# A change to a kernel

A Trainium2 kernel in raw Bass. Each change is traced through the code before it is run; then its result is given, and at the end why.

## The inputs

From the reference program:

~~~python
kernel_name = 'mk_adaln_ffn_d1_seqx_r2_61f93a'
_drawn_inputs = setup_inputs
def setup_inputs(seed: int=0):
    np.random.seed(seed)
    _w = jnp.asarray
    def _rec_inputs():
        import jax
        import jax.numpy as jnp
        _rk = jax.random.key(seed)
        x = -7.109e-05 + 0.9999 * jax.random.normal(jax.random.fold_in(_rk, 1), (8, 512, 2048), jnp.float32)
        _lenS = 512 - jax.random.randint(jax.random.fold_in(_rk, 7), (8,), 0, max(1, 512 // 4) + 1, jnp.int32)
        _lenS2 = 512 - jax.random.randint(jax.random.fold_in(_rk, 8), (8,), 0, max(1, 512 // 4) + 1, jnp.int32)
        itok_B_4_50 = jax.random.randint(jax.random.fold_in(_rk, 11), (8,), 4, 51, jnp.int32)
        return (x, itok_B_4_50)
    x, itok_B_4_50 = _rec_inputs()
    def _L0_cond_setup():
        import jax, jax.numpy as jnp
        import numpy as np
        RANK = 16
        ALPHA = 16.0
        SCALING = ALPHA / RANK
        key = jax.random.key(seed)
        k1, k2, k3, k4 = jax.random.split(key, 4)
        batch, n_tok, d_in, d_out, n_adapters, rank = (8, 1024, 2048, 2048, 64, RANK)
        x = jax.random.normal(k1, (batch, n_tok, d_in), dtype=jnp.float32)
        A = jax.random.normal(k2, (n_adapters, d_out, rank), dtype=jnp.float32) * 0.02
        B = jax.random.normal(k3, (n_adapters, rank, d_in), dtype=jnp.float32)
        adapter_ids = jax.random.randint(k4, (batch,), 0, n_adapters, dtype=jnp.int32)
        return {'x': x, 'A': A, 'B': B, 'adapter_ids': adapter_ids}
    _L0_cond_all = _L0_cond_setup()
    _L0_cond_in = {k: v for k, v in _L0_cond_all.items() if k in ('A', 'B')}
    del _L0_cond_all
    def _L0_ffn_setup():
        import jax, jax.numpy as jnp
        import numpy as np
        BATCH, TOK, DIM, OUT = (4, 1024, 2048, 2048)
        E, R, TOP_K = (8, 16, 2)
        SCALING = 16.0 / R
        key = jax.random.key(seed)
        ks = jax.random.split(key, 6)
        return {'x': jax.random.normal(ks[0], (BATCH, TOK, DIM), dtype=jnp.float32), 'W_base': jax.random.normal(ks[1], (OUT, DIM), dtype=jnp.float32) / np.sqrt(DIM), 'b_base': jax.random.normal(ks[2], (OUT,), dtype=jnp.float32) * 0.01, 'W_gate': jax.random.normal(ks[3], (E, DIM), dtype=jnp.float32) * 0.01, 'A': jax.random.normal(ks[4], (E, R, DIM), dtype=jnp.float32) / np.sqrt(DIM), 'B': jax.random.normal(ks[5], (OUT, OUT // OUT * R * 0 + R), dtype=jnp.float32)[None].repeat(E, 0) * 0.0 + jax.random.normal(ks[5], (E, OUT, R), dtype=jnp.float32) * 0.02}
    _L0_ffn_all = _L0_ffn_setup()
    _L0_ffn_in = {k: v for k, v in _L0_ffn_all.items() if k in ('W_base', 'b_base', 'W_gate', 'A', 'B')}
    del _L0_ffn_all
    return {'x': x, 'itok_B_4_50': itok_B_4_50, 'L0_cond_A': _L0_cond_in['A'], 'L0_cond_B': _L0_cond_in['B'], 'L0_ffn_W_base': _L0_ffn_in['W_base'], 'L0_ffn_b_base': _L0_ffn_in['b_base'], 'L0_ffn_W_gate': _L0_ffn_in['W_gate'], 'L0_ffn_A': _L0_ffn_in['A'], 'L0_ffn_B': _L0_ffn_in['B']}
def setup_inputs(seed=0):
    import zlib
    import numpy as np
    out = dict(_drawn_inputs(seed))
    spreads = {}
    factors = {'L0_ffn_b_base': 8.0}
    for name, (base, spread) in spreads.items():
        noise = np.random.default_rng([zlib.crc32(name.encode()), seed]).standard_normal(out[name].shape)
        drawn = base * np.exp(spread * noise) if base else spread * noise
        out[name] = jnp.asarray(drawn.astype(out[name].dtype))
    for name, factor in factors.items():
        out[name] = (out[name] * factor).astype(out[name].dtype)
    return out
~~~

## The kernel

This version passes the check below.

~~~python
from contextlib import ExitStack
import concourse.bass as bass
from concourse import mybir
F32 = mybir.dt.float32
BF16 = mybir.dt.bfloat16
I32 = mybir.dt.int32
ALU = mybir.AluOpType
ACT = mybir.ActivationFunctionType
AX_X = mybir.AxisListType.X
P = 128
BATCH, TOK, DIM = 8, 512, 2048
RANK = 16
EXPERTS = 8
CH = DIM // P
QUARTERS = 4
QW = DIM // QUARTERS
QC = CH // QUARTERS
SLOTS = 4
ROUNDS = BATCH // SLOTS
STRIPS = 4
SUB = TOK // P
OUT_BANKS = 4
PARTS = 3
HOLD = RANK + EXPERTS
def adaln_ffn_kernel(nc, xT, ids, A, B, WT, bias, WgT, AeT, BeT, fold, spread, block8, rank_desc, ident, out):
    with ExitStack() as ctx:
        def sb(name, shape, dt):
            return ctx.enter_context(nc.sbuf_tensor(name, shape, dt))
        def ps(name, shape):
            return ctx.enter_context(nc.psum_tensor(name, shape, F32))
        def sem(name):
            return ctx.enter_context(nc.semaphore(name))
        x_sb = sb("x_sb", [P, SLOTS, CH, TOK], F32)
        w_ring = x_sb[:, SLOTS - 1, :, :].rearrange("p (s c) n -> p s c n", s=QUARTERS)
        aeT_sb = x_sb[:, SLOTS - 2, 0:QC, :].rearrange("p c n -> p (c n)").rearrange(
            "p (c n) -> p c n", c=CH)
        early = x_sb[:, SLOTS - 2, QC:3 * QC, :].rearrange("p c n -> p (c n)")
        a_raw = early[:, 0:DIM].rearrange("p (b c r) -> p b c r", b=BATCH, c=CH)
        own_sb = early[:, DIM:DIM + BATCH * P].rearrange("p (b k r) -> p b k r", b=BATCH, r=RANK)
        a_m1 = sb("a_m1", [P, DIM], F32)
        a_sb = a_m1[:, :].rearrange("p (c b r) -> p c b r", c=CH, b=BATCH)
        a_cols = a_m1[:, :].rearrange("p (c k) -> p c k", c=CH)
        m0_sb = sb("m0_sb", [P, DIM], F32)
        m_sb = [m0_sb, a_m1]
        b_raw = sb("b_raw", [P, SLOTS, CH, RANK], F32)
        b_sb = sb("b_sb", [P, SLOTS, CH, 2, RANK], F32)
        be_sb = sb("be_sb", [P, DIM], F32)
        wg_sb = sb("wg_sb", [P, CH, EXPERTS], F32)
        bias_sb = sb("bias_sb", [P, CH], F32)
        ids_sb = sb("ids_sb", [1, BATCH], I32)
        g_parts = sb("g_parts", [P, PARTS, DIM], BF16)
        g_rest = sb("g_rest", [P, 2, QW], F32)
        g_stack = sb("g_stack", [PARTS * RANK, 2, DIM], BF16)
        lg_sb = sb("lg_sb", [P, HOLD], F32)
        head_sb = sb("head_sb", [P, BATCH, HOLD], F32)
        h_sb = sb("h_sb", [P, BATCH, RANK], F32)
        hd_sb = sb("hd_sb", [P, 2, EXPERTS, RANK], F32)
        fold_sb = sb("fold_sb", [PARTS * RANK, P], BF16)
        block8_sb = sb("block8_sb", [P, EXPERTS, RANK], F32)
        desc_sb = sb("desc_sb", [P, SUB, EXPERTS], F32)
        ident_sb = sb("ident_sb", [P, P], F32)
        bx_sb = sb("bx_sb", [P, TOK], F32)
        hold_sb = sb("hold_sb", [P, SUB, HOLD], F32)
        z_sb = sb("z_sb", [P, SUB, EXPERTS, RANK], F32)
        zt_sb = sb("zt_sb", [P, 2, TOK], F32)
        e_a = sb("e_a", [P, SUB, EXPERTS], F32)
        e_b = sb("e_b", [P, SUB, EXPERTS], F32)
        e_c = sb("e_c", [P, SUB, EXPERTS], F32)
        e_d = sb("e_d", [P, SUB, EXPERTS], F32)
        col = sb("col", [P, 8, SUB], F32)
        out_ps = [ps(f"out_ps{i}", [P, TOK]) for i in range(OUT_BANKS)]
        m_ps = [ps(f"m_ps{i}", [P, QW]) for i in range(2)]
        bx_ps = ps("bx_ps", [P, TOK])
        tok_ps = ps("tok_ps", [P, TOK])
        hold_ps = tok_ps[:, 0:SUB * HOLD].rearrange("p (s h) -> p s h", s=SUB)
        head_ps = tok_ps[:, 0:BATCH * HOLD].rearrange("p (b h) -> p b h", b=BATCH)
        ids_loaded = sem("ids_loaded")
        a_loaded = sem("a_loaded")
        be_loaded = sem("be_loaded")
        ae_loaded = sem("ae_loaded")
        consts_loaded = sem("consts_loaded")
        b_loaded = [sem(f"b_loaded{i}") for i in range(SLOTS)]
        a_packed = sem("a_packed")
        own_ready = sem("own_ready")
        b_ready = sem("b_ready")
        w_loaded = [sem(f"w_loaded{i}") for i in range(QUARTERS)]
        w_used = sem("w_used")
        x_loaded = [sem(f"x_loaded{i}") for i in range(SLOTS)]
        x_stored = [sem(f"x_stored{i}") for i in range(SLOTS)]
        h_done = sem("h_done")
        lg_done = sem("lg_done")
        head_done = sem("head_done")
        ps_read = sem("ps_read")
        g_part1 = sem("g_part1")
        g_part2 = sem("g_part2")
        g_part3 = sem("g_part3")
        g_stacked = [sem(f"g_stacked{i}") for i in range(2)]
        hd_ready = sem("hd_ready")
        bx_done = sem("bx_done")
        bx_ready = sem("bx_ready")
        hold_done = sem("hold_done")
        step = sem("step")
        shifted = sem("shifted")
        exp_ready = sem("exp_ready")
        route_ready = sem("route_ready")
        z_ready = sem("z_ready")
        zt_done = sem("zt_done")
        zt_ready = sem("zt_ready")
        m_done = sem("m_done")
        m_ready = sem("m_ready")
        out_done = sem("out_done")
        out_ready = sem("out_ready")
        N_CONSTS = 7
        block = ctx.enter_context(nc.Block())
        @block.sync
        def _(sp):
            sp.dma_start(ids_sb[:, :], ids).then_inc(ids_loaded, 16)
            sp.wait_ge(ids_loaded, 16)
            which = [sp.value_load(ids_sb[0:1, b:b + 1], min_val=0, max_val=A.shape[0] - 1) for b in range(BATCH)]
            for b in range(BATCH):
                sp.dma_start(a_raw[:, b:b + 1, :, :], A[bass.ds(which[b], 1)].rearrange("a p c r -> p a c r")).then_inc(a_loaded, 16)
            sp.dma_start(aeT_sb, AeT).then_inc(ae_loaded, 16)
            def load_w(q, s):
                sp.dma_start(w_ring[:, s, :, :], WT[q, s]).then_inc(w_loaded[s], 16)
            def load_x(b, s):
                sp.dma_start(b_raw[:, s:s + 1, :, :], B[bass.ds(which[b], 1)].rearrange("a p c r -> p a c r")).then_inc(b_loaded[s], 16)
                for q in range(QUARTERS):
                    sp.dma_start(x_sb[:, s, q * QC:(q + 1) * QC, :], xT[b, q]).then_inc(x_loaded[s], 16)
            for s in range(QUARTERS):
                load_w(0, s)
            with sp.Fori(1, QUARTERS) as q:
                for s in range(QUARTERS):
                    sp.wait_ge(w_used, q * QUARTERS + (s + 1 - QUARTERS))
                    sp.dma_start(w_ring[:, s, :, :], WT[bass.ds(q, 1), s].rearrange("a p c n -> p (a c) n")).then_inc(w_loaded[s], 16)
            sp.dma_start(be_sb[:, :], BeT).then_inc(be_loaded, 16)
            load_x(0, 0)
            load_x(1, 1)
            sp.wait_ge(head_done, 1)
            load_x(2, 2)
            sp.wait_ge(w_used, QUARTERS * QUARTERS)
            load_x(3, 3)
            def store(b, s):
                for q in range(QUARTERS):
                    sp.wait_ge(out_ready, b * CH + (q + 1) * QC)
                    sp.dma_start(out[b, q], x_sb[:, s, q * QC:(q + 1) * QC, :]).then_inc(x_stored[s], 16)
            for s in range(SLOTS):
                store(s, s)
                if s > 0:
                    sp.wait_ge(x_stored[s - 1], 16 * QUARTERS)
                    load_x(SLOTS + s - 1, s - 1)
            sp.wait_ge(x_stored[SLOTS - 1], 16 * QUARTERS)
            load_x(BATCH - 1, SLOTS - 1)
            for s in range(SLOTS):
                store(SLOTS + s, s)
            for s in range(SLOTS):
                sp.wait_ge(x_stored[s], ROUNDS * 16 * QUARTERS)
        @block.gpsimd
        def _(pool):
            def double_b(b):
                pool.wait_ge(b_loaded[b % SLOTS], 16 * (b // SLOTS + 1))
                if b >= SLOTS:
                    pool.wait_ge(bx_done, b - SLOTS + 1)
                pool.tensor_copy(b_sb[:, b % SLOTS, :, :, :],
                                 b_raw[:, b % SLOTS, :, :].unsqueeze(2).to_broadcast([P, CH, 2, RANK])).then_inc(b_ready, 1)
            for b in range(SLOTS):
                double_b(b)
            pool.wait_ge(g_part3, QUARTERS)
            for b in range(BATCH):
                if b >= 2:
                    pool.wait_ge(m_done, (b - 1) * QUARTERS)
                for k in range(PARTS):
                    pool.dma_start(g_stack[k * RANK:(k + 1) * RANK, b % 2, :],
                                   g_parts[b * RANK:(b + 1) * RANK, k, :]).then_inc(g_stacked[b % 2], 16)
                if 3 <= b < 3 + SLOTS:
                    double_b(b - 3 + SLOTS)
        @block.scalar
        def _(act):
            act.dma_start(wg_sb[:, :, :], WgT).then_inc(consts_loaded, 16)
            act.dma_start(bias_sb[:, :], bias).then_inc(consts_loaded, 16)
            act.dma_start(fold_sb[:, :], fold).then_inc(consts_loaded, 16)
            act.dma_start(block8_sb[:, :, :], block8).then_inc(consts_loaded, 16)
            act.dma_start(desc_sb[:, :, :], rank_desc).then_inc(consts_loaded, 16)
            act.dma_start(ident_sb[:, :], ident).then_inc(consts_loaded, 16)
            act.dma_start(lg_sb[:, 0:RANK], spread).then_inc(consts_loaded, 16)
            act.wait_ge(a_loaded, 16 * BATCH)
            act.activation(a_sb[:, :, BATCH // 2:, :], a_raw[:, BATCH // 2:, :, :].rearrange("p b c r -> p c b r"),
                           ACT.Copy).then_inc(a_packed, 1)
            with act.Fori(0, QUARTERS // 2) as h:
                for j in range(2):
                    act.wait_ge(w_used, h * (2 * QUARTERS) + (j + 1) * QUARTERS)
                    act.activation(g_parts[:, 0, bass.ds(h * (2 * QW) + j * QW, QW)], m_ps[j][:, :], ACT.Copy).then_inc(g_part1, 1)
                    act.wait_ge(ps_read, h * 2 + (j + 4))
                    act.activation(g_parts[:, 1, bass.ds(h * (2 * QW) + j * QW, QW)], g_rest[:, j, :], ACT.Copy).then_inc(g_part2, 1)
            def copy_m(g, s, q):
                act.wait_ge(m_done, g * (SLOTS * QUARTERS) + (s * QUARTERS + q + 1))
                if s >= 2:
                    act.wait_ge(out_done, g * (SLOTS * CH) + (s - 1) * CH)
                act.activation(m_sb[s % 2][:, q * QW:(q + 1) * QW], m_ps[q % 2][:, :], ACT.Copy).then_inc(m_ready, 1)
            with act.Fori(0, ROUNDS) as g:
                for s in range(SLOTS):
                    act.wait_ge(bx_done, g * SLOTS + (s + 1))
                    if s >= 1:
                        act.wait_ge(hold_done, g * SLOTS + s)
                    act.activation(bx_sb[:, :], bx_ps[:, :], ACT.Copy).then_inc(bx_ready, 1)
                    copy_m(g, s, 0)
                    act.wait_ge(shifted, g * SLOTS + (s + 1))
                    act.activation(e_b[:, :, :], e_a[:, :, :], ACT.Exp).then_inc(exp_ready, 1)
                    for q in range(1, QUARTERS):
                        copy_m(g, s, q)
                    act.wait_ge(zt_done, g * SLOTS + (s + 1))
                    act.activation(zt_sb[:, s % 2, :], bx_ps[:, :], ACT.Copy).then_inc(zt_ready, 1)
                act.wait_ge(out_done, g * (SLOTS * CH) + SLOTS * CH)
        @block.vector
        def _(dve):
            dve.wait_ge(consts_loaded, 16 * N_CONSTS)
            dve.tensor_copy(own_sb, ident_sb[:, :].rearrange("p (b r) -> p b r", b=BATCH).unsqueeze(2).to_broadcast(
                [P, BATCH, P // RANK, RANK])).then_inc(own_ready, 1)
            dve.wait_ge(a_loaded, 16 * BATCH)
            dve.tensor_copy(a_sb[:, :, 0:BATCH // 2, :],
                            a_raw[:, 0:BATCH // 2, :, :].rearrange("p b c r -> p c b r")).then_inc(a_packed, 1)
            dve.wait_ge(h_done, 1)
            dve.tensor_copy(h_sb[:, :, :].rearrange("p b r -> p (b r)"), bx_ps[:, 0:P]).then_inc(ps_read, 1)
            dve.wait_ge(lg_done, 1)
            dve.tensor_scalar(lg_sb[:, RANK:HOLD], tok_ps[:, 0:EXPERTS], 0.5, None, ALU.mult).then_inc(ps_read, 1)
            dve.wait_ge(head_done, 1)
            dve.tensor_copy(head_sb[:, :, :], head_ps).then_inc(ps_read, 1)
            with dve.Fori(0, QUARTERS // 2) as h:
                for j in range(2):
                    part = bass.ds(h * (2 * QW) + j * QW, QW)
                    dve.wait_ge(g_part1, h * 2 + (j + 1))
                    dve.tensor_tensor(g_rest[:, j, :], m_ps[j][:, :], g_parts[:, 0, part], ALU.subtract).then_inc(ps_read, 1)
                    dve.wait_ge(g_part2, h * 2 + (j + 1))
                    dve.tensor_tensor(g_parts[:, 2, part], g_rest[:, j, :], g_parts[:, 1, part], ALU.subtract).then_inc(g_part3, 1)
            def wide(c):
                return col[:, c, :].unsqueeze(2).to_broadcast([P, SUB, EXPERTS])
            N_STEPS = 20
            def routing(g, s):
                count = [0]
                def then(ins):
                    count[0] += 1
                    ins.then_inc(step, 1)
                    dve.wait_ge(step, g * (SLOTS * N_STEPS) + (s * N_STEPS + count[0]))
                dve.wait_ge(hold_done, g * SLOTS + (s + 1))
                then(dve.tensor_copy(hold_sb[:, :, :], hold_ps))
                logits = hold_sb[:, :, RANK:HOLD]
                then(dve.tensor_reduce(col[:, 0, :], logits, AX_X, ALU.max))
                dve.tensor_tensor(e_a[:, :, :], logits, wide(0), ALU.subtract).then_inc(shifted, 1)
                dve.wait_ge(exp_ready, g * SLOTS + (s + 1))
                then(dve.tensor_reduce(col[:, 1, :], e_b[:, :, :], AX_X, ALU.add))
                then(dve.reciprocal(col[:, 2, :], col[:, 1, :]))
                then(dve.tensor_tensor(e_a[:, :, :], e_b[:, :, :], wide(2), ALU.mult))
                then(dve.tensor_reduce(col[:, 3, :], e_a[:, :, :], AX_X, ALU.max))
                then(dve.tensor_tensor(e_b[:, :, :], e_a[:, :, :], wide(3), ALU.is_equal))
                then(dve.tensor_tensor(e_c[:, :, :], e_b[:, :, :], desc_sb[:, :, :], ALU.mult))
                then(dve.tensor_reduce(col[:, 4, :], e_c[:, :, :], AX_X, ALU.max))
                then(dve.tensor_tensor(e_b[:, :, :], e_c[:, :, :], wide(4), ALU.is_equal))
                then(dve.scalar_tensor_tensor(out=e_c[:, :, :], in0=e_b[:, :, :], scalar=-2.0, in1=e_a[:, :, :],
                                              op0=ALU.mult, op1=ALU.add))
                then(dve.tensor_reduce(col[:, 5, :], e_c[:, :, :], AX_X, ALU.max))
                then(dve.tensor_tensor(e_d[:, :, :], e_c[:, :, :], wide(5), ALU.is_equal))
                then(dve.tensor_tensor(e_c[:, :, :], e_d[:, :, :], desc_sb[:, :, :], ALU.mult))
                then(dve.tensor_reduce(col[:, 6, :], e_c[:, :, :], AX_X, ALU.max))
                then(dve.tensor_tensor(e_d[:, :, :], e_c[:, :, :], wide(6), ALU.is_equal))
                then(dve.tensor_tensor(e_c[:, :, :], e_b[:, :, :], e_d[:, :, :], ALU.add))
                then(dve.tensor_tensor(e_d[:, :, :], e_a[:, :, :], e_c[:, :, :], ALU.mult))
                then(dve.tensor_reduce(col[:, 7, :], e_d[:, :, :], AX_X, ALU.add))
                then(dve.reciprocal(col[:, 0, :], col[:, 7, :]))
                assert count[0] == N_STEPS
                dve.tensor_tensor(e_a[:, :, :], e_d[:, :, :], wide(0), ALU.mult).then_inc(route_ready, 1)
                dve.wait_ge(route_ready, g * SLOTS + (s + 1))
                if s >= 1:
                    dve.wait_ge(zt_done, g * SLOTS + s)
                for t in range(SUB):
                    z = dve.tensor_tensor(z_sb[:, t, :, :],
                                          hold_sb[:, t, 0:RANK].unsqueeze(1).to_broadcast([P, EXPERTS, RANK]),
                                          e_a[:, t, :].unsqueeze(2).to_broadcast([P, EXPERTS, RANK]), ALU.mult)
                z.then_inc(z_ready, 1)
            def diagonal(g, s):
                if s >= 2:
                    dve.wait_ge(m_done, g * (SLOTS * QUARTERS) + (s - 1) * QUARTERS)
                b_h = h_sb[:, bass.ds(g * SLOTS + s, 1), :]
                dve.tensor_tensor(hd_sb[:, s % 2, :, :], b_h.to_broadcast([P, EXPERTS, RANK]), block8_sb[:, :, :],
                                  ALU.mult).then_inc(hd_ready, 1)
            def finish(g, s, chunks):
                for c in chunks:
                    dve.wait_ge(out_done, g * (SLOTS * CH) + (s * CH + c + 1))
                    dve.scalar_tensor_tensor(out=x_sb[:, s, c, :], in0=out_ps[c % OUT_BANKS][:, :],
                                             scalar=bias_sb[:, c:c + 1], in1=x_sb[:, s, c, :],
                                             op0=ALU.add, op1=ALU.add).then_inc(out_ready, 1)
            with dve.Fori(0, ROUNDS) as g:
                diagonal(g, 0)
                routing(g, 0)
                for s in range(SLOTS):
                    last = s == SLOTS - 1
                    if not last:
                        diagonal(g, s + 1)
                    finish(g, s, range(0, 8))
                    if not last:
                        routing(g, s + 1)
                    finish(g, s, range(8, CH))
        @block.tensor
        def _(pe):
            pe.wait_ge(a_packed, 2)
            pe.wait_ge(ae_loaded, 16)
            for c in range(CH):
                mm = pe.matmul(bx_ps[:, 0:P], aeT_sb[:, c, :], a_cols[:, c, :], start=(c == 0), stop=(c == CH - 1))
            mm.then_inc(h_done, 1)
            pe.wait_ge(consts_loaded, 16 * N_CONSTS)
            for c in range(CH):
                mm = pe.matmul(tok_ps[:, 0:EXPERTS], a_cols[:, c, :], wg_sb[:, c, :], start=(c == 0), stop=(c == CH - 1))
            mm.then_inc(lg_done, 1)
            pe.wait_ge(own_ready, 1)
            pe.wait_ge(ps_read, 2)
            for b in range(BATCH):
                own = own_sb[:, b, :, :].rearrange("p k r -> p (k r)")
                mm = pe.matmul(head_ps[:, b, :], own, lg_sb[:, :], start=True, stop=True)
            mm.then_inc(head_done, 1)
            with pe.Fori(0, QUARTERS // 2) as h:
                for j in range(2):
                    pe.wait_ge(ps_read, h * 2 + (j + 2))
                    for s in range(QUARTERS):
                        pe.wait_ge(w_loaded[s], h * 32 + 16 * (j + 1))
                        for i in range(QC):
                            c = s * QC + i
                            mm = pe.matmul(m_ps[j][:, :], a_cols[:, c, :], w_ring[:, s, i, :],
                                           start=(c == 0), stop=(c == CH - 1))
                        mm.then_inc(w_used, 1)
            def multiply_b(g, s):
                pe.wait_ge(x_loaded[s], g * (16 * QUARTERS) + 16 * QUARTERS)
                pe.wait_ge(b_ready, g * SLOTS + (s + 1))
                if s >= 1:
                    pe.wait_ge(zt_ready, g * SLOTS + s)
                for c in range(CH):
                    j = c % STRIPS
                    own = b_sb[:, s, c, :, :].rearrange("p k r -> p (k r)")
                    mm = pe.matmul(bx_ps[32 * j:32 * (j + 1), :], own, x_sb[:, s, c, :],
                                   start=(c < STRIPS), stop=(c >= CH - STRIPS))
                mm.then_inc(bx_done, 1)
            def multiply_head(g, s):
                pe.wait_ge(bx_ready, g * SLOTS + (s + 1))
                if s >= 1:
                    pe.wait_ge(z_ready, g * SLOTS + s)
                for t in range(SUB):
                    mm = pe.matmul(hold_ps[:, t, :], bx_sb[:, t * P:(t + 1) * P],
                                   head_sb[:, bass.ds(g * SLOTS + s, 1), :].rearrange("p a h -> p (a h)"),
                                   start=True, stop=True)
                mm.then_inc(hold_done, 1)
            def multiply_m(g, s, quarters):
                for q in quarters:
                    if q == 0:
                        pe.wait_ge(hd_ready, g * SLOTS + (s + 1))
                        pe.wait_ge(g_stacked[s % 2], g * (2 * 16 * PARTS) + (s // 2 + 1) * 16 * PARTS)
                    if s * QUARTERS + q >= 2:
                        pe.wait_ge(m_ready, g * (SLOTS * QUARTERS) + (s * QUARTERS + q - 1))
                    part = slice(q * QW, (q + 1) * QW)
                    pe.matmul(m_ps[q % 2][:, :], hd_sb[:, s % 2, :, :].rearrange("p e r -> p (e r)"), be_sb[:, part],
                              start=True, stop=False)
                    pe.matmul(m_ps[q % 2][:, :], fold_sb[:, :], g_stack[:, s % 2, part],
                              start=False, stop=True).then_inc(m_done, 1)
            def turn_z(g, s):
                pe.wait_ge(z_ready, g * SLOTS + (s + 1))
                for t in range(SUB):
                    mm = pe.transpose(bx_ps[:, t * P:(t + 1) * P], z_sb[:, t, :, :].rearrange("p e r -> p (e r)"),
                                      ident_sb[:, :])
                mm.then_inc(zt_done, 1)
            def multiply_out(g, s, chunks):
                for c in chunks:
                    if c == 0:
                        pe.wait_ge(zt_ready, g * SLOTS + (s + 1))
                    if c % QC == 0:
                        pe.wait_ge(m_ready, g * (SLOTS * QUARTERS) + (s * QUARTERS + c // QC + 1))
                    if s * CH + c >= OUT_BANKS:
                        pe.wait_ge(out_ready, g * (SLOTS * CH) + (s * CH + c + 1 - OUT_BANKS))
                    pe.matmul(out_ps[c % OUT_BANKS][:, :], m_sb[s % 2][:, c * P:(c + 1) * P], zt_sb[:, s % 2, :],
                              start=True, stop=True).then_inc(out_done, 1)
            pe.wait_ge(be_loaded, 16)
            pe.wait_ge(ps_read, 3 + QUARTERS)
            with pe.Fori(0, ROUNDS) as g:
                multiply_b(g, 0)
                multiply_head(g, 0)
                multiply_m(g, 0, range(QUARTERS))
                turn_z(g, 0)
                for s in range(SLOTS):
                    nxt = s + 1 < SLOTS
                    multiply_out(g, s, range(0, 4))
                    if nxt:
                        multiply_b(g, s + 1)
                    multiply_out(g, s, range(4, 8))
                    if nxt:
                        multiply_head(g, s + 1)
                        multiply_m(g, s + 1, range(0, 2))
                    multiply_out(g, s, range(8, 12))
                    if nxt:
                        multiply_m(g, s + 1, range(2, 4))
                        turn_z(g, s + 1)
                    multiply_out(g, s, range(12, 16))
                pe.wait_ge(out_ready, g * (SLOTS * CH) + SLOTS * CH)
def kernel(x, itok_B_4_50, L0_cond_A, L0_cond_B, L0_ffn_W_base, L0_ffn_b_base, L0_ffn_W_gate, L0_ffn_A, L0_ffn_B):
    import ml_dtypes
    import numpy as np
    import concourse.bacc as bacc
    from concourse.bass_utils import run_bass_kernel_spmd
    def lay(a):
        return np.ascontiguousarray(a)
    x, W = np.asarray(x), np.asarray(L0_ffn_W_base)
    eye, rank_eye = np.eye(P, dtype=np.float32), np.eye(RANK, dtype=np.float32)
    arrays = {
        "xT": lay(x.reshape(BATCH, TOK, QUARTERS, QC, P).transpose(0, 2, 4, 3, 1)),
        "ids": lay(np.asarray(itok_B_4_50).reshape(1, BATCH)),
        "A": lay(np.asarray(L0_cond_A).reshape(-1, P, CH, RANK)),
        "B": lay(np.asarray(L0_cond_B).reshape(-1, RANK, CH, P).transpose(0, 3, 2, 1)),
        "WT": lay(W.reshape(QUARTERS, QW, P, QUARTERS, QC).transpose(0, 3, 2, 4, 1)),
        "bias": lay(np.asarray(L0_ffn_b_base).reshape(CH, P).T),
        "WgT": lay(np.asarray(L0_ffn_W_gate).reshape(EXPERTS, P, CH).transpose(1, 2, 0)),
        "AeT": lay(np.asarray(L0_ffn_A).reshape(EXPERTS * RANK, P, CH).transpose(1, 2, 0)),
        "BeT": lay(np.asarray(L0_ffn_B).transpose(0, 2, 1).reshape(EXPERTS * RANK, DIM)),
        "fold": lay(np.tile(rank_eye, (PARTS, EXPERTS)).astype(ml_dtypes.bfloat16)),
        "spread": lay(np.tile(rank_eye * 0.5, (BATCH, 1))),
        "block8": lay(np.kron(np.eye(EXPERTS, dtype=np.float32), np.ones((RANK, RANK), np.float32)).reshape(P, EXPERTS, RANK)),
        "rank_desc": lay(np.broadcast_to(np.arange(EXPERTS, 0, -1, dtype=np.float32), (P, SUB, EXPERTS))),
        "ident": eye,
    }
    nc = bacc.Bacc("TRN2", target_bir_lowering=False, num_devices=1)
    args = [nc.dram_tensor(name, a.shape, mybir.dt.from_np(a.dtype), kind="ExternalInput").ap()
            for name, a in arrays.items()]
    out = nc.dram_tensor("out", (BATCH, QUARTERS, P, QC, TOK), F32, kind="ExternalOutput").ap()
    adaln_ffn_kernel(nc, *args, out)
    r = run_bass_kernel_spmd(nc, [arrays], core_ids=[0])
    got = r.results[0]["out"].reshape(BATCH, QUARTERS, P, QC, TOK)
    return lay(got.transpose(0, 4, 1, 3, 2).reshape(BATCH, TOK, DIM))
~~~

## The check

Each version is built for the chip and then run in the instruction-level simulator with its race detector on. The run must end, and the outputs must be finite and agree with the reference within bounds. A version can fail by a data race, a semaphore race, a deadlock, NaN or inf, wrong values, a read of memory that it has not written, or a refusal by the build. The simulator fills memory that was never written with NaN and refuses most reads of bytes that still belong to an earlier tile. The race detector takes semaphore waits and drains, with what follows from them, as order. Queue order serves between TensorE's matmuls and transposes, except in the row-tile case below; on another engine it does not order a compute instruction's write after an earlier compute instruction's read, whatever the distance. It also counts as data races, when nothing orders them, two engines on one PSUM bank and 32-partition quadrant, reads included; two matmuls from different row tiles of one tiling mode into one bank and quadrant; and two Pool instructions in which different Q7 cores both read or both write the same 16 partitions, the cores being counted from each operand's start partition. A wait on an engine's compute instruction covers its earlier compute instructions. Most reads of SBUF or PSUM bytes last written under another tensor's name are refused, padding included.

## Change 1, to the kernel above

~~~diff
--- before.py
+++ after.py
@@ -22,6 +22,13 @@
 OUT_BANKS = 4
 PARTS = 3
 HOLD = RANK + EXPERTS
+HALF = P // 2
+HX = EXPERTS // 2
+PAIRS = QUARTERS // 2
+A_STEPS = 2
+G_STEPS = A_STEPS + QUARTERS
+def place(b):
+    return 2 * (b % SLOTS) + b // SLOTS
 def adaln_ffn_kernel(nc, xT, ids, A, B, WT, bias, WgT, AeT, BeT, fold, spread, block8, rank_desc, ident, out):
     with ExitStack() as ctx:
         def sb(name, shape, dt):
@@ -50,12 +57,13 @@
         ids_sb = sb("ids_sb", [1, BATCH], I32)
         g_parts = sb("g_parts", [P, PARTS, DIM], BF16)
         g_rest = sb("g_rest", [P, 2, QW], F32)
-        g_stack = sb("g_stack", [PARTS * RANK, 2, DIM], BF16)
+        g_swap = sb("g_swap", [P, PARTS, DIM], BF16)
         lg_sb = sb("lg_sb", [P, HOLD], F32)
         head_sb = sb("head_sb", [P, BATCH, HOLD], F32)
         h_sb = sb("h_sb", [P, BATCH, RANK], F32)
         hd_sb = sb("hd_sb", [P, 2, EXPERTS, RANK], F32)
-        fold_sb = sb("fold_sb", [PARTS * RANK, P], BF16)
+        fold_sb = sb("fold_sb", [P, HX, HX * RANK], BF16)
+        fold_cur = sb("fold_cur", [P, 2, HX * RANK], BF16)
         block8_sb = sb("block8_sb", [P, EXPERTS, RANK], F32)
         desc_sb = sb("desc_sb", [P, SUB, EXPERTS], F32)
         ident_sb = sb("ident_sb", [P, P], F32)
@@ -79,6 +87,7 @@
         be_loaded = sem("be_loaded")
         ae_loaded = sem("ae_loaded")
         consts_loaded = sem("consts_loaded")
+        ident_loaded = sem("ident_loaded")
         b_loaded = [sem(f"b_loaded{i}") for i in range(SLOTS)]
         a_packed = sem("a_packed")
         own_ready = sem("own_ready")
@@ -90,11 +99,12 @@
         h_done = sem("h_done")
         lg_done = sem("lg_done")
         head_done = sem("head_done")
-        ps_read = sem("ps_read")
+        dve_early = sem("dve_early")
         g_part1 = sem("g_part1")
         g_part2 = sem("g_part2")
         g_part3 = sem("g_part3")
-        g_stacked = [sem(f"g_stacked{i}") for i in range(2)]
+        act_swapped = sem("act_swapped")
+        dve_swapped = sem("dve_swapped")
         hd_ready = sem("hd_ready")
         bx_done = sem("bx_done")
         bx_ready = sem("bx_ready")
@@ -110,35 +120,51 @@
         m_ready = sem("m_ready")
         out_done = sem("out_done")
         out_ready = sem("out_ready")
-        N_CONSTS = 7
+        N_CONSTS = 6
         block = ctx.enter_context(nc.Block())
+        def gather_a(eng, b, index):
+            p = place(b)
+            eng.dma_start(a_raw[:, p:p + 1, :, :], A[bass.ds(index, 1)].rearrange("a p c r -> p a c r")).then_inc(a_loaded, 16)
+        def pack_a(c0, copy):
+            return copy(a_sb[:, c0:c0 + QC, :, :], a_raw[:, :, c0:c0 + QC, :].rearrange("p b c r -> p c b r"))
         @block.sync
         def _(sp):
             sp.dma_start(ids_sb[:, :], ids).then_inc(ids_loaded, 16)
-            sp.wait_ge(ids_loaded, 16)
-            which = [sp.value_load(ids_sb[0:1, b:b + 1], min_val=0, max_val=A.shape[0] - 1) for b in range(BATCH)]
-            for b in range(BATCH):
-                sp.dma_start(a_raw[:, b:b + 1, :, :], A[bass.ds(which[b], 1)].rearrange("a p c r -> p a c r")).then_inc(a_loaded, 16)
-            sp.dma_start(aeT_sb, AeT).then_inc(ae_loaded, 16)
             def load_w(q, s):
                 sp.dma_start(w_ring[:, s, :, :], WT[q, s]).then_inc(w_loaded[s], 16)
-            def load_x(b, s):
+            for s in range(2):
+                load_w(0, s)
+            sp.wait_ge(ids_loaded, 16)
+            which = [None] * BATCH
+            for b in range(0, BATCH, 2):
+                which[b] = sp.value_load(ids_sb[0:1, b:b + 1], min_val=0, max_val=A.shape[0] - 1)
+                gather_a(sp, b, which[b])
+            for s in range(2, QUARTERS):
+                load_w(0, s)
+            for b in range(1, BATCH, 2):
+                which[b] = sp.value_load(ids_sb[0:1, b:b + 1], min_val=0, max_val=B.shape[0] - 1)
+            def load_b(b, s):
                 sp.dma_start(b_raw[:, s:s + 1, :, :], B[bass.ds(which[b], 1)].rearrange("a p c r -> p a c r")).then_inc(b_loaded[s], 16)
-                for q in range(QUARTERS):
+            def load_x(b, s, quarters=range(QUARTERS)):
+                for q in quarters:
                     sp.dma_start(x_sb[:, s, q * QC:(q + 1) * QC, :], xT[b, q]).then_inc(x_loaded[s], 16)
-            for s in range(QUARTERS):
-                load_w(0, s)
+            load_b(0, 0)
             with sp.Fori(1, QUARTERS) as q:
                 for s in range(QUARTERS):
                     sp.wait_ge(w_used, q * QUARTERS + (s + 1 - QUARTERS))
                     sp.dma_start(w_ring[:, s, :, :], WT[bass.ds(q, 1), s].rearrange("a p c n -> p (a c) n")).then_inc(w_loaded[s], 16)
+                sp.dma_start(x_sb[:, 0, bass.ds(q * QC - QC, QC), :],
+                             xT[0, bass.ds(q - 1, 1)].rearrange("a p c n -> p (a c) n")).then_inc(x_loaded[0], 16)
+            sp.dma_start(aeT_sb, AeT).then_inc(ae_loaded, 16)
+            load_x(0, 0, [QUARTERS - 1])
             sp.dma_start(be_sb[:, :], BeT).then_inc(be_loaded, 16)
-            load_x(0, 0)
+            load_b(1, 1)
             load_x(1, 1)
+            sp.wait_ge(w_used, QUARTERS * QUARTERS)
             sp.wait_ge(head_done, 1)
-            load_x(2, 2)
-            sp.wait_ge(w_used, QUARTERS * QUARTERS)
-            load_x(3, 3)
+            for s in range(2, SLOTS):
+                load_b(s, s)
+                load_x(s, s)
             def store(b, s):
                 for q in range(QUARTERS):
                     sp.wait_ge(out_ready, b * CH + (q + 1) * QC)
@@ -147,8 +173,10 @@
                 store(s, s)
                 if s > 0:
                     sp.wait_ge(x_stored[s - 1], 16 * QUARTERS)
+                    load_b(SLOTS + s - 1, s - 1)
                     load_x(SLOTS + s - 1, s - 1)
             sp.wait_ge(x_stored[SLOTS - 1], 16 * QUARTERS)
+            load_b(BATCH - 1, SLOTS - 1)
             load_x(BATCH - 1, SLOTS - 1)
             for s in range(SLOTS):
                 store(SLOTS + s, s)
@@ -162,75 +190,81 @@
                     pool.wait_ge(bx_done, b - SLOTS + 1)
                 pool.tensor_copy(b_sb[:, b % SLOTS, :, :, :],
                                  b_raw[:, b % SLOTS, :, :].unsqueeze(2).to_broadcast([P, CH, 2, RANK])).then_inc(b_ready, 1)
-            for b in range(SLOTS):
+            for b in range(BATCH):
                 double_b(b)
-            pool.wait_ge(g_part3, QUARTERS)
-            for b in range(BATCH):
-                if b >= 2:
-                    pool.wait_ge(m_done, (b - 1) * QUARTERS)
-                for k in range(PARTS):
-                    pool.dma_start(g_stack[k * RANK:(k + 1) * RANK, b % 2, :],
-                                   g_parts[b * RANK:(b + 1) * RANK, k, :]).then_inc(g_stacked[b % 2], 16)
-                if 3 <= b < 3 + SLOTS:
-                    double_b(b - 3 + SLOTS)
         @block.scalar
         def _(act):
+            act.wait_ge(ids_loaded, 16)
+            for b in range(1, BATCH, 2):
+                gather_a(act, b, act.value_load(ids_sb[0:1, b:b + 1], min_val=0, max_val=A.shape[0] - 1))
+            act.dma_start(ident_sb[:, :], ident).then_inc(ident_loaded, 16)
             act.dma_start(wg_sb[:, :, :], WgT).then_inc(consts_loaded, 16)
             act.dma_start(bias_sb[:, :], bias).then_inc(consts_loaded, 16)
-            act.dma_start(fold_sb[:, :], fold).then_inc(consts_loaded, 16)
+            act.dma_start(fold_sb[:, :, :], fold).then_inc(consts_loaded, 16)
             act.dma_start(block8_sb[:, :, :], block8).then_inc(consts_loaded, 16)
             act.dma_start(desc_sb[:, :, :], rank_desc).then_inc(consts_loaded, 16)
-            act.dma_start(ident_sb[:, :], ident).then_inc(consts_loaded, 16)
             act.dma_start(lg_sb[:, 0:RANK], spread).then_inc(consts_loaded, 16)
             act.wait_ge(a_loaded, 16 * BATCH)
-            act.activation(a_sb[:, :, BATCH // 2:, :], a_raw[:, BATCH // 2:, :, :].rearrange("p b c r -> p c b r"),
-                           ACT.Copy).then_inc(a_packed, 1)
+            for c0 in (QC, 3 * QC):
+                pack_a(c0, lambda o, i: act.activation(o, i, ACT.Copy)).then_inc(a_packed, 1)
             with act.Fori(0, QUARTERS // 2) as h:
                 for j in range(2):
+                    part = bass.ds(h * (2 * QW) + j * QW, QW)
                     act.wait_ge(w_used, h * (2 * QUARTERS) + (j + 1) * QUARTERS)
-                    act.activation(g_parts[:, 0, bass.ds(h * (2 * QW) + j * QW, QW)], m_ps[j][:, :], ACT.Copy).then_inc(g_part1, 1)
-                    act.wait_ge(ps_read, h * 2 + (j + 4))
-                    act.activation(g_parts[:, 1, bass.ds(h * (2 * QW) + j * QW, QW)], g_rest[:, j, :], ACT.Copy).then_inc(g_part2, 1)
-            def copy_m(g, s, q):
-                act.wait_ge(m_done, g * (SLOTS * QUARTERS) + (s * QUARTERS + q + 1))
+                    act.activation(g_parts[:, 0, part], m_ps[j][:, :], ACT.Copy).then_inc(g_part1, 1)
+                    act.wait_ge(dve_early, h * 2 + (A_STEPS + j + 1))
+                    act.activation(g_parts[:, 1, part], g_rest[:, j, :], ACT.Copy).then_inc(g_part2, 1)
+                    act.wait_ge(g_part2, h * 2 + (j + 1))
+                    for k in range(2):
+                        act.activation(g_swap[0:HALF, k, part], g_parts[HALF:P, k, part], ACT.Copy)
+                        act.activation(g_swap[HALF:P, k, part], g_parts[0:HALF, k, part], ACT.Copy).then_inc(act_swapped, 1)
+            def copy_m(g, s, pair):
+                act.wait_ge(m_done, g * (SLOTS * PAIRS) + (s * PAIRS + pair + 1))
                 if s >= 2:
                     act.wait_ge(out_done, g * (SLOTS * CH) + (s - 1) * CH)
-                act.activation(m_sb[s % 2][:, q * QW:(q + 1) * QW], m_ps[q % 2][:, :], ACT.Copy).then_inc(m_ready, 1)
+                for i in range(2):
+                    for j in range(2):
+                        q = 2 * pair + (i ^ j)
+                        copied = act.activation(m_sb[s % 2][HALF * i:HALF * (i + 1), q * QW:(q + 1) * QW],
+                                                m_ps[i][HALF * j:HALF * (j + 1), :], ACT.Copy)
+                copied.then_inc(m_ready, 1)
             with act.Fori(0, ROUNDS) as g:
                 for s in range(SLOTS):
                     act.wait_ge(bx_done, g * SLOTS + (s + 1))
                     if s >= 1:
                         act.wait_ge(hold_done, g * SLOTS + s)
                     act.activation(bx_sb[:, :], bx_ps[:, :], ACT.Copy).then_inc(bx_ready, 1)
-                    copy_m(g, s, 0)
                     act.wait_ge(shifted, g * SLOTS + (s + 1))
                     act.activation(e_b[:, :, :], e_a[:, :, :], ACT.Exp).then_inc(exp_ready, 1)
-                    for q in range(1, QUARTERS):
-                        copy_m(g, s, q)
+                    for pair in range(PAIRS):
+                        copy_m(g, s, pair)
                     act.wait_ge(zt_done, g * SLOTS + (s + 1))
                     act.activation(zt_sb[:, s % 2, :], bx_ps[:, :], ACT.Copy).then_inc(zt_ready, 1)
                 act.wait_ge(out_done, g * (SLOTS * CH) + SLOTS * CH)
         @block.vector
         def _(dve):
-            dve.wait_ge(consts_loaded, 16 * N_CONSTS)
+            dve.wait_ge(a_loaded, 16 * BATCH)
+            for c0 in (0, 2 * QC):
+                pack_a(c0, dve.tensor_copy).then_inc(dve_early, 1)
+            dve.wait_ge(ident_loaded, 16)
             dve.tensor_copy(own_sb, ident_sb[:, :].rearrange("p (b r) -> p b r", b=BATCH).unsqueeze(2).to_broadcast(
                 [P, BATCH, P // RANK, RANK])).then_inc(own_ready, 1)
-            dve.wait_ge(a_loaded, 16 * BATCH)
-            dve.tensor_copy(a_sb[:, :, 0:BATCH // 2, :],
-                            a_raw[:, 0:BATCH // 2, :, :].rearrange("p b c r -> p c b r")).then_inc(a_packed, 1)
-            dve.wait_ge(h_done, 1)
-            dve.tensor_copy(h_sb[:, :, :].rearrange("p b r -> p (b r)"), bx_ps[:, 0:P]).then_inc(ps_read, 1)
-            dve.wait_ge(lg_done, 1)
-            dve.tensor_scalar(lg_sb[:, RANK:HOLD], tok_ps[:, 0:EXPERTS], 0.5, None, ALU.mult).then_inc(ps_read, 1)
-            dve.wait_ge(head_done, 1)
-            dve.tensor_copy(head_sb[:, :, :], head_ps).then_inc(ps_read, 1)
             with dve.Fori(0, QUARTERS // 2) as h:
                 for j in range(2):
                     part = bass.ds(h * (2 * QW) + j * QW, QW)
                     dve.wait_ge(g_part1, h * 2 + (j + 1))
-                    dve.tensor_tensor(g_rest[:, j, :], m_ps[j][:, :], g_parts[:, 0, part], ALU.subtract).then_inc(ps_read, 1)
+                    dve.tensor_tensor(g_rest[:, j, :], m_ps[j][:, :], g_parts[:, 0, part], ALU.subtract).then_inc(dve_early, 1)
                     dve.wait_ge(g_part2, h * 2 + (j + 1))
                     dve.tensor_tensor(g_parts[:, 2, part], g_rest[:, j, :], g_parts[:, 1, part], ALU.subtract).then_inc(g_part3, 1)
+                    dve.wait_ge(g_part3, h * 2 + (j + 1))
+                    dve.tensor_copy(g_swap[0:HALF, 2, part], g_parts[HALF:P, 2, part])
+                    dve.tensor_copy(g_swap[HALF:P, 2, part], g_parts[0:HALF, 2, part]).then_inc(dve_swapped, 1)
+            dve.wait_ge(lg_done, 1)
+            dve.tensor_scalar(lg_sb[:, RANK:HOLD], tok_ps[:, 0:EXPERTS], 0.5, None, ALU.mult).then_inc(dve_early, 1)
+            dve.wait_ge(h_done, 1)
+            dve.tensor_copy(h_sb[:, :, :].rearrange("p b r -> p (b r)"), bx_ps[:, 0:P]).then_inc(dve_early, 1)
+            dve.wait_ge(head_done, 1)
+            dve.tensor_copy(head_sb[:, :, :], head_ps).then_inc(dve_early, 1)
             def wide(c):
                 return col[:, c, :].unsqueeze(2).to_broadcast([P, SUB, EXPERTS])
             N_STEPS = 20
@@ -277,10 +311,11 @@
                 z.then_inc(z_ready, 1)
             def diagonal(g, s):
                 if s >= 2:
-                    dve.wait_ge(m_done, g * (SLOTS * QUARTERS) + (s - 1) * QUARTERS)
-                b_h = h_sb[:, bass.ds(g * SLOTS + s, 1), :]
-                dve.tensor_tensor(hd_sb[:, s % 2, :, :], b_h.to_broadcast([P, EXPERTS, RANK]), block8_sb[:, :, :],
-                                  ALU.mult).then_inc(hd_ready, 1)
+                    dve.wait_ge(m_done, g * (SLOTS * PAIRS) + (s - 1) * PAIRS)
+                dve.tensor_tensor(hd_sb[:, s % 2, :, :], h_sb[:, bass.ds(g + 2 * s, 1), :].to_broadcast([P, EXPERTS, RANK]),
+                                  block8_sb[:, :, :], ALU.mult).then_inc(hd_ready, 1)
+                dve.tensor_copy(fold_cur[:, s % 2, :],
+                                fold_sb[:, bass.ds(g + 2 * (s % 2), 1), :].rearrange("p a k -> p (a k)")).then_inc(hd_ready, 1)
             def finish(g, s, chunks):
                 for c in chunks:
                     dve.wait_ge(out_done, g * (SLOTS * CH) + (s * CH + c + 1))
@@ -300,24 +335,12 @@
                     finish(g, s, range(8, CH))
         @block.tensor
         def _(pe):
-            pe.wait_ge(a_packed, 2)
-            pe.wait_ge(ae_loaded, 16)
-            for c in range(CH):
-                mm = pe.matmul(bx_ps[:, 0:P], aeT_sb[:, c, :], a_cols[:, c, :], start=(c == 0), stop=(c == CH - 1))
-            mm.then_inc(h_done, 1)
-            pe.wait_ge(consts_loaded, 16 * N_CONSTS)
-            for c in range(CH):
-                mm = pe.matmul(tok_ps[:, 0:EXPERTS], a_cols[:, c, :], wg_sb[:, c, :], start=(c == 0), stop=(c == CH - 1))
-            mm.then_inc(lg_done, 1)
-            pe.wait_ge(own_ready, 1)
-            pe.wait_ge(ps_read, 2)
-            for b in range(BATCH):
-                own = own_sb[:, b, :, :].rearrange("p k r -> p (k r)")
-                mm = pe.matmul(head_ps[:, b, :], own, lg_sb[:, :], start=True, stop=True)
-            mm.then_inc(head_done, 1)
+            for n in range(2):
+                pe.wait_ge(dve_early, n + 1)
+                pe.wait_ge(a_packed, n + 1)
             with pe.Fori(0, QUARTERS // 2) as h:
                 for j in range(2):
-                    pe.wait_ge(ps_read, h * 2 + (j + 2))
+                    pe.wait_ge(dve_early, h * 2 + (j + A_STEPS - 1))
                     for s in range(QUARTERS):
                         pe.wait_ge(w_loaded[s], h * 32 + 16 * (j + 1))
                         for i in range(QC):
@@ -325,6 +348,20 @@
                             mm = pe.matmul(m_ps[j][:, :], a_cols[:, c, :], w_ring[:, s, i, :],
                                            start=(c == 0), stop=(c == CH - 1))
                         mm.then_inc(w_used, 1)
+            pe.wait_ge(consts_loaded, 16 * N_CONSTS)
+            for c in range(CH):
+                mm = pe.matmul(tok_ps[:, 0:EXPERTS], a_cols[:, c, :], wg_sb[:, c, :], start=(c == 0), stop=(c == CH - 1))
+            mm.then_inc(lg_done, 1)
+            pe.wait_ge(ae_loaded, 16)
+            for c in range(CH):
+                mm = pe.matmul(bx_ps[:, 0:P], aeT_sb[:, c, :], a_cols[:, c, :], start=(c == 0), stop=(c == CH - 1))
+            mm.then_inc(h_done, 1)
+            pe.wait_ge(own_ready, 1)
+            pe.wait_ge(dve_early, G_STEPS + 1)
+            for b in range(BATCH):
+                own = own_sb[:, b, :, :].rearrange("p k r -> p (k r)")
+                mm = pe.matmul(head_ps[:, b, :], own, lg_sb[:, :], start=True, stop=True)
+            mm.then_inc(head_done, 1)
             def multiply_b(g, s):
                 pe.wait_ge(x_loaded[s], g * (16 * QUARTERS) + 16 * QUARTERS)
                 pe.wait_ge(b_ready, g * SLOTS + (s + 1))
@@ -342,21 +379,29 @@
                     pe.wait_ge(z_ready, g * SLOTS + s)
                 for t in range(SUB):
                     mm = pe.matmul(hold_ps[:, t, :], bx_sb[:, t * P:(t + 1) * P],
-                                   head_sb[:, bass.ds(g * SLOTS + s, 1), :].rearrange("p a h -> p (a h)"),
+                                   head_sb[:, bass.ds(g + 2 * s, 1), :].rearrange("p a h -> p (a h)"),
                                    start=True, stop=True)
                 mm.then_inc(hold_done, 1)
-            def multiply_m(g, s, quarters):
-                for q in quarters:
-                    if q == 0:
-                        pe.wait_ge(hd_ready, g * SLOTS + (s + 1))
-                        pe.wait_ge(g_stacked[s % 2], g * (2 * 16 * PARTS) + (s // 2 + 1) * 16 * PARTS)
-                    if s * QUARTERS + q >= 2:
-                        pe.wait_ge(m_ready, g * (SLOTS * QUARTERS) + (s * QUARTERS + q - 1))
-                    part = slice(q * QW, (q + 1) * QW)
-                    pe.matmul(m_ps[q % 2][:, :], hd_sb[:, s % 2, :, :].rearrange("p e r -> p (e r)"), be_sb[:, part],
+            def multiply_m(g, s, pair):
+                diagonals = pe.snap(g * (2 * SLOTS) + 2 * (s + 1))
+                pairs = pe.snap(g * (SLOTS * PAIRS) + (s * PAIRS + pair))
+                pe.wait_ge(be_loaded, 16)
+                if pair == 0:
+                    pe.wait_ge(hd_ready, diagonals)
+                if s * PAIRS + pair >= 1:
+                    pe.wait_ge(m_ready, pairs)
+                tiles = [(i, j, slice(HALF * i, HALF * (i + 1)),
+                          slice((2 * pair + (i ^ j)) * QW, (2 * pair + (i ^ j) + 1) * QW)) for i in range(2) for j in range(2)]
+                for i, j, rows, cols in tiles:
+                    pe.matmul(m_ps[i][HALF * j:HALF * (j + 1), :],
+                              hd_sb[rows, s % 2, HX * i:HX * (i + 1), :].rearrange("p e r -> p (e r)"), be_sb[rows, cols],
                               start=True, stop=False)
-                    pe.matmul(m_ps[q % 2][:, :], fold_sb[:, :], g_stack[:, s % 2, part],
-                              start=False, stop=True).then_inc(m_done, 1)
+                for k in range(PARTS):
+                    for i, j, rows, cols in tiles:
+                        g_part = (g_parts if i == s // 2 else g_swap)[rows, k, cols]
+                        mm = pe.matmul(m_ps[i][HALF * j:HALF * (j + 1), :], fold_cur[rows, s % 2, :], g_part,
+                                       start=False, stop=(k == PARTS - 1))
+                mm.then_inc(m_done, 1)
             def turn_z(g, s):
                 pe.wait_ge(z_ready, g * SLOTS + (s + 1))
                 for t in range(SUB):
@@ -367,18 +412,20 @@
                 for c in chunks:
                     if c == 0:
                         pe.wait_ge(zt_ready, g * SLOTS + (s + 1))
-                    if c % QC == 0:
-                        pe.wait_ge(m_ready, g * (SLOTS * QUARTERS) + (s * QUARTERS + c // QC + 1))
+                    if c % (2 * QC) == 0:
+                        pe.wait_ge(m_ready, g * (SLOTS * PAIRS) + (s * PAIRS + c // (2 * QC) + 1))
                     if s * CH + c >= OUT_BANKS:
                         pe.wait_ge(out_ready, g * (SLOTS * CH) + (s * CH + c + 1 - OUT_BANKS))
                     pe.matmul(out_ps[c % OUT_BANKS][:, :], m_sb[s % 2][:, c * P:(c + 1) * P], zt_sb[:, s % 2, :],
                               start=True, stop=True).then_inc(out_done, 1)
-            pe.wait_ge(be_loaded, 16)
-            pe.wait_ge(ps_read, 3 + QUARTERS)
+            pe.wait_ge(act_swapped, 2 * QUARTERS)
+            pe.wait_ge(dve_swapped, QUARTERS)
+            pe.wait_ge(dve_early, G_STEPS + 3)
             with pe.Fori(0, ROUNDS) as g:
                 multiply_b(g, 0)
                 multiply_head(g, 0)
-                multiply_m(g, 0, range(QUARTERS))
+                for pair in range(PAIRS):
+                    multiply_m(g, 0, pair)
                 turn_z(g, 0)
                 for s in range(SLOTS):
                     nxt = s + 1 < SLOTS
@@ -388,10 +435,10 @@
                     multiply_out(g, s, range(4, 8))
                     if nxt:
                         multiply_head(g, s + 1)
-                        multiply_m(g, s + 1, range(0, 2))
+                        multiply_m(g, s + 1, 0)
                     multiply_out(g, s, range(8, 12))
                     if nxt:
-                        multiply_m(g, s + 1, range(2, 4))
+                        multiply_m(g, s + 1, 1)
                         turn_z(g, s + 1)
                     multiply_out(g, s, range(12, 16))
                 pe.wait_ge(out_ready, g * (SLOTS * CH) + SLOTS * CH)
@@ -414,7 +461,8 @@
         "WgT": lay(np.asarray(L0_ffn_W_gate).reshape(EXPERTS, P, CH).transpose(1, 2, 0)),
         "AeT": lay(np.asarray(L0_ffn_A).reshape(EXPERTS * RANK, P, CH).transpose(1, 2, 0)),
         "BeT": lay(np.asarray(L0_ffn_B).transpose(0, 2, 1).reshape(EXPERTS * RANK, DIM)),
-        "fold": lay(np.tile(rank_eye, (PARTS, EXPERTS)).astype(ml_dtypes.bfloat16)),
+        "fold": lay(np.tile(np.eye(HALF, dtype=np.float32).reshape(HALF, HX, 1, RANK), (2, 1, HX, 1)).reshape(
+            P, HX, HALF).astype(ml_dtypes.bfloat16)),
         "spread": lay(np.tile(rank_eye * 0.5, (BATCH, 1))),
         "block8": lay(np.kron(np.eye(EXPERTS, dtype=np.float32), np.ones((RANK, RANK), np.float32)).reshape(P, EXPERTS, RANK)),
         "rank_desc": lay(np.broadcast_to(np.arange(EXPERTS, 0, -1, dtype=np.float32), (P, SUB, EXPERTS))),
~~~

### Trace

1. The hunks in order.
- Constants: HALF=64, HX=4, PAIRS=2, A_STEPS=2, G_STEPS=6, `place(b)`=2(b%4)+b//4.
- Buffers: `g_stack` goes; `g_swap` [128,3,2048] BF16, `fold_sb` [128,4,64] and `fold_cur` [128,2,64] come.
- Semaphores: `ident_loaded`, `dve_early` (for `ps_read`), `act_swapped`, `dve_swapped`; N_CONSTS=6.
- sync: A gathers split with scalar; x0 quarters loaded inside the W loop; `aeT_sb` loaded later.
- gpsimd: only `double_b`, b=0..7.
- scalar and vector: packing by chunk quarters, half swaps, paired `copy_m`, `fold_cur`.
- tensor: G first, then logits, h and head; `multiply_m` in 64×64 tiles.
- host: new `fold`.

2. Space. `g_swap` adds 12288 bytes per partition, `g_stack` frees 8192; fold grows from 256 to 512 and `fold_cur` adds 256. Net is about +4.6 KB. Total: x_sb 131072; a_m1 and m0 16384; b_raw 4096; b_sb 8192; be 8192; wg 512; bias 64; ids 32; g_parts 12288; g_rest 4096; g_swap 12288; lg 96; head 768; h 512; hd 1024; fold 512; fold_cur 256; block8 512; desc 128; ident 512; bx 2048; hold 384; z 2048; zt 4096; e_* 512; col 128. The sum is 210752, against about 208 KiB = 212992. It fits with about 2.2 KB over. PSUM stays at 8 banks.

3. A order. `place` sends 0,4,1,5,2,6,3,7 to positions 0..7. Batch b=4g+s sits at 2s+g, matching `bass.ds(g + 2 * s, 1)` on h and head. Columns are p·16+r, so batches s (g=0,1) occupy rows 32s..32s+31 and s//2 names the 64-row half. Within the half the row offset is 16·(2(s%2)+g).

4. Fold. Host: eye(64) reshaped (64,4,1,16), tiled (2,1,4,1): fold[p,a,e·16+r]=1 where p%64=16a+r. `fold_cur` takes a=g+2(s%2), which is step 3's offset. Output column e·16+r receives G row 16a+r. Correct.

5. Tiles of `multiply_m`. For (i,j): rows half i, output m_ps[i] half j, columns q=2·pair+(i^j). hd rows of half i, experts 4i..4i+3, give M rows 64i..64i+63; the diagonal h exists only there. The output partitions hold 64 M rows for half i. G for half i operand rows must be batch s's half: if i==s//2, `g_parts` rows of half i are that half; otherwise `g_swap` in half i holds the other half, again s//2. Correct. `copy_m` writes m_sb half i at quarter q from m_ps[i] half j. Correct, and all four (i,q) are covered for each pair.

6. Are there row-tile conflicts? Row tile i writes only bank m_ps[i]; the two column tiles j write different quadrants. So different row tiles never share a bank, the case the Trainium skill's PSUM page forbids. Start flags clear bits only in the written quadrants of the bank; j=0 and j=1 are separate. Four matmuls per tile accumulate, start on the first. Correct.
Are earlier banks clear of other tilings? G used full-row matmuls on m_ps, all evacuated: `act_swapped` 8 follows each g_part1 read, and `dve_early` 9 the DVE reads. One tiling mode at a time is otherwise queue order.

7. Waits of `dve_early`: two packs →1,2; four g_rest →3..6; lg 7; h 8; head 9. G loop h=0,j=0 waits 1; j=1 waits 2; h=1,j=0 waits 3 (g_rest 0 done); j=1 waits 4. m_ps[0] reuse needs g_rest of quarter 0, value 3. That closes, and DVE's g_part1 wait covers ACT's read. ACT waits h·2+3+j: 3,4,5,6. Correct. Head waits 7 = G_STEPS+1, main waits 9. `g_rest[:, j]` rewritten at h=1: ACT's read came under g_part2 1, which DVE waited on. DVE's own earlier read by the third-part subtract is covered by its g_part3 wait. Good.

8. Swaps. ACT writes `g_swap` slices k=0,1 after waiting on its own g_part2 n, which covers its earlier g_part1 write. Increments fall on the second of each pair, 2 per quarter, 8 in all; PE waits 8. DVE's part: 4, PE waits 4. The instruction moves 64 partitions from start 64 to start 0, single input, so no two-input quadrant hazard. `g_parts` itself is covered: act_swapped and dve_swapped follow every write. Does DVE read g_parts slice 0 under ACT concurrent reads? Reads only.

9. PSUM collisions: ACT copies m_ps[0] while DVE waits for g_part1; fine. While DVE reads m_ps[j], does PE write it? PE is on the other j. Main loop: `copy_m` waits m_done on the last matmul. Is m_done, attached only to the final tile's matmul, enough across row tiles? The Trainium skill's tensor page says matmuls complete in program order. PE's next pair waits m_ready `pairs`: s=0,pair 1 waits 1; g=1,s=0,pair=0 has s·2+pair=0, no wait, but PE's out chunks of s=3 waited m_ready 8. Closed. `copied` is the last of four; ACT's earlier ones are covered.

10. hd and `fold_cur` reuse: DVE s=2 waits m_done 2, 2(s-1), covering s=0's pairs. At g=1, s=0, the earlier reader is g=0,s=2; DVE had finished s=3 chunks, after out_done following m. hd_ready: two per slot, so PE waits 2(s+1)+8g, both included. fold load is within consts_loaded: DVE itself does not wait consts_loaded now. `fold_sb`, `block8_sb`, `desc_sb`, `bias_sb` reads by DVE come after lg_done, which PE raised after waiting consts 96. Transitive order closes it. `lg_sb` columns likewise.

11. m_sb[1] is `a_m1`: ACT first writes at s=1 after m_done, with PE's a_cols reads earlier in its queue. m0 fresh.

12. x region aliases. W ring is slot 3; aeT and `early` lie in slot 2. Slot 2 loads wait w_used 16 and head_done 1; head follows the aeT matmuls, and own_sb reads. a_raw reads: a_packed and dve_early waited by PE before. own_sb write: own_ready waited. Does aeT at slot-2 chunks 0..3 overlap a_raw in 4..11? No. own_sb covers 2048+1024 floats of 4096, in range.
x0 load in the Fori: chunk (q-1)·4, q=1..3, quarters 0..2, then 3: x_loaded[0]=64 total. Slot 0 was fresh.

13. Gathers: a_loaded 16·8 from two queues, only the full total is waited on. ACT value_load waits ids_loaded 16. `which` odd takes the bound B.shape[0]-1, A and B both 64 rows. w_loaded[s]: q=0 DMA gives 16; h=0 j=0 waits 16; reload waits w_used 4(q-1)+s+1. Two DMAs of one slot are never in flight together. x_loaded and consts wait on totals.

14. Could the reorder deadlock? Pool: `double_b(4)` waits b_loaded[0] 32, loaded after slot 0's store; nothing else queues on Pool. b_raw slot rewrite: load_b(4) after x_stored, after out_ready, after bx_done, after b_ready. ACT now puts Exp before `copy_m`: shifted depends on hold_done, which PE raises in multiply_head before multiply_m in both prologue and loop. At s+1, PE does head, m pair 0, out 8..11 (out_ready for chunks 4..7, DVE finish 0..7 precedes routing). Then DVE routing(s+1) waits exp_ready; ACT needs bx_done, hold_done, shifted, all met. PE pair 1 needs m_ready from ACT after Exp. turn_z needs z_ready, DVE's routing, independent of m. No cycle: out 8..11 needs out_ready up to chunk 7, delivered before routing.
ACT `copy_m` s≥2 waits out_done (s-1)·16, slot s-2 complete; earlier in PE. Fine.

15. Operand legality. `pe.snap(g * ...)` is computed in a Fori and used in waits; the language allows snap of expressions or registers only as `snap(reg)` is described, so an expression is an open point. Matmul fp32 start and bf16 accumulate mix in one group, as before. Tile position comes from start partitions 0/64 with 64 rows and 64 columns: legal multiples. g_swap bf16 is exact, so values stay equal to the previous split.

16. WAR in `pack_a` and bx: h matmul writes bx_ps after G; `multiply_b` waits dve_early 9. tok_ps: head waits 7, hold via main 9. own_sb is written by DVE after packing; a_raw is disjoint. DVE's z loop is unchanged.

17. Weighing: no fault followed from any step. The riskiest access is the 64×64 tile accumulation, closed by `m_ps[i][HALF * j:HALF * (j + 1), :]`, which gives each row tile its own bank. Residual risk lies in `snap` on an expression and the 2.2 KB of SBUF margin. The forecast is a pass.

Verdict before the run: it passes the check (chance of passing: 80 in 100).

### Result

The version failed with a data race.

~~~text
RaceCondition: Single-core race (core 0)
READ(h_sb) without proper synchronization with prior op WRITE(h_sb) which is DVE instruction #21, but this READ is only synchronized with DVE instructions through #20.
Prior Instruction I-737 : DVE TensorCopy wait:S[h_done]>=1 out=[dt.float32@h_sb_set:[[128, 128], [1, 128]]] in=[dt.float32@bx_ps_set:[[512, 128], [1, 128]]]  update:S[dve_early]++1
Current Instruction I-745 : DVE TensorTensor out=[dt.float32@hd_sb_set:[[256, 128], [1, 128]]] in=[dt.float32@h_sb_set:R[DVE_tmp_750][[128, 128], [0, 8], [1, 16]], dt.float32@block8_sb_set:[[128, 128], [1, 128]]] op=AluOpType.mult  update:S[hd_ready]++1
~~~

## Trying a fix

The message says that the first `diagonal` multiply, I-745, reads `h_sb` while its order reaches DVE instruction #20 only; the copy that writes `h_sb`, I-737, is #21. Before the change PE did the h product first, and `ps_read` 2 before the head matmuls covered that copy, so `head_done` brought the order back to DVE. Now `dve_early` counts two packs, four rests, lg as 7 and h as 8. The changed line `pe.wait_ge(dve_early, G_STEPS + 1)` stops at 7, so `head_done` certifies lg, #20, and not h. A repair must put the h copy's completion before the diagonal's read. Counting 8 at the head wait restores the old chain and needs no new wait. `head_sb` has no such gap: only PE reads it, after count 9.

~~~diff
--- before.py
+++ after.py
@@ -358,5 +358,5 @@
             mm.then_inc(h_done, 1)
             pe.wait_ge(own_ready, 1)
-            pe.wait_ge(dve_early, G_STEPS + 1)
+            pe.wait_ge(dve_early, G_STEPS + 2)
             for b in range(BATCH):
                 own = own_sb[:, b, :, :].rearrange("p k r -> p (k r)")
~~~

PE will wait for `dve_early` 8, then raise `head_done`; DVE waits for that before its head copy and the diagonal, so #21 is ordered. The copy needs only `h_done`, raised earlier, so no deadlock follows. Increment 9 comes after `head_done` and so after this wait. Buffers do not change. The remaining risk is a later fault hidden by this one, in the 64 by 64 tiles, the half swaps or the values; their waits and indices recount correctly. Chance of passing: 87 in 100.

The patched version passed the check.

The run confirms that counting 8 at the head wait orders the `h_sb` copy before the diagonal, and that no second fault was hidden; the patched version was not run on a chip. It cures the missing order. What it gives up is the overlap of the head matmuls with the `h_sb` copy. The code also allows a DVE wait for `dve_early` 8 just before `dve.wait_ge(head_done, 1)`, where increment 9 is ordered after the wait; it would keep that overlap, and it was not run.

## Why change 1 failed

At g=0, s=0 `diagonal` skips its `m_done` wait, so the order of its read rests on `dve.wait_ge(head_done, 1)`. Before the change `h_sb` was copied before the `lg_sb` scaling, so a wait that covered the scaling covered both.

The rule is in the message; the Trainium skill's VectorE page agrees that queue order does not make a read after write safe. The same page measured that one intervening DVE op removed the stale read, and the `head_sb` copy intervenes, so on the chip likely only the checker objects; this shape is not run.

The trace in hindsight. Step 7 went wrong by omission. It listed "lg 7; h 8; head 9" and then "Head waits 7 = G_STEPS+1, main waits 9", without asking which engine holds each wait. The wait for 9 is PE's; DVE, which reads `h_sb` in `diagonal`, has none.

Step 10 visited that very instruction and traced `block8_sb` back through `lg_done`, but never its other input, `h_sb`. Step 16 looked at writes over earlier reads, not at DVE's read of its own earlier write.

The printed code showed it: `dve.wait_ge(head_done, 1)` leads back to 7, one short of the `h_sb` copy, and no later DVE wait precedes `diagonal(g, 0)`.

The SBUF sum of 210752 stands on recount. Step 15's open point on `pe.snap` was no fault: the patched version keeps both calls and passed the check.

To carry over. When a change reorders writes on one engine under a counted semaphore, recount which of them each old wait still covers, and check the engine's own later reads as well as the other engines'.
